# A change to a kernel

A Trainium2 kernel in raw Bass. Each change is traced through the code before it is run; then its result is given, and at the end why.

## The inputs

From the reference program:

~~~python
kernel_name = 'mk_decoder_postln_d1_seqx_r8_cbb2b7'
~~~

The reference program's inputs, by name, type and shape:

~~~text
x: float32 [32, 128, 128]
ctx_1024: float32 [32, 128, 128]
mask_Bx1xSxS2_bk1: bool [32, 1, 128, 128]
L0_attn_w_in: float32 [812, 128]
L0_attn_w_out: float32 [128, 256]
L0_attn_dt_bias: float32 [4]
L0_attn_D: float32 [4]
L0_xattn_Wq: float32 [128, 128]
L0_xattn_bq: float32 [128]
L0_xattn_Wk: float32 [128, 128]
L0_xattn_bk: float32 [128]
L0_xattn_Wv: float32 [128, 128]
L0_xattn_bv: float32 [128]
L0_xattn_Wo: float32 [128, 128]
L0_xattn_bo: float32 [128]
L0_ffn_gate_w: float32 [16, 128]
L0_ffn_gate_bias: float32 [16]
L0_ffn_Wg: float32 [16, 64, 128]
L0_ffn_Wu: float32 [16, 64, 128]
L0_ffn_Wd: float32 [16, 128, 64]
L0_ffn_Ws_g: float32 [128, 128]
L0_ffn_Ws_u: float32 [128, 128]
L0_ffn_Ws_d: float32 [128, 128]
~~~

## The kernel

This version passes the check below. Parts that the changes do not touch are left out, as marked.

~~~python
from contextlib import ExitStack
import concourse.bass as bass
from concourse import mybir
F32 = mybir.dt.float32
F32R = mybir.dt.float32r
BF16 = mybir.dt.bfloat16
U8 = mybir.dt.uint8
ALU = mybir.AluOpType
ACT = mybir.ActivationFunctionType
AX_X = mybir.AxisListType.X
P = 128
NSEQ = 32
GS = 4
NG = NSEQ // GS
GT = GS * P
D_INNER = 256
HEADS = 4
HD = D_INNER // HEADS
ROT = 32
PLAIN = P - ROT
SMALL = 3 * HEADS + ROT
# ... lines 22 to 24 left out
ROUND = 12582912.0
TWO_PI = 6.283185
# ... lines 27 to 38 left out
class Sem:
    def __init__(self, ctx, nc, name, n=1, by=1):
        self.sem = ctx.enter_context(nc.semaphore(name))
        self.n, self.by = n, by
    def prime(self, eng):
        eng.sem_inc(self.sem, 2 * self.n * self.by)
    def at(self, g, k=0):
        return (g * self.n + (2 * self.n + k + 1)) * self.by
class DmaSem:
    def __init__(self, ctx, nc, name, dmas=1):
        self.sem = [ctx.enter_context(nc.semaphore(f"{name}{k}")) for k in range(2)]
        self.step = 16 * dmas
    def prime(self, eng):
        for s in self.sem:
            eng.sem_inc(s, self.step)
    def at(self, g, par):
        return g * (self.step // 2) + self.step * (4 - par) // 2
# ... lines 56 to 61 left out
def bc(ap, shape):
    return ap.to_broadcast(shape)
def residual_dve(dve, g, bank, other, normed, done, passed, res, stats, mv, times=1.0):
    dve.wait_ge(normed.sem, normed.at(g - 1, 3))
    dve.scalar_tensor_tensor(res[:, :, :], other, times, bank[:, :].rearrange("p (b d) -> p b d", b=GS), ALU.mult, ALU.add)\
# ... lines 67 to 71 left out
    dve.sem_inc(passed, 1)
    for b in range(GS):
        dve.bn_aggr(mv[:, b, :], stats[:, b, :]).then_inc(done.sem, 1)
def normalise_pool(pool, g, res_ready, done, res, mv, rstd, norm_c, out, out_free=None):
    pool.wait_ge(res_ready.sem, res_ready.at(g, 2 * GS))
    pool.tensor_tensor(rstd[:, :], mv[:, :, 1], norm_c[:, 0, :], ALU.add).then_inc(done.sem, 1)
    pool.tensor_tensor(res[:, :, :], res[:, :, :], bc(mv[:, :, 0:1], [P, GS, P]), ALU.subtract).then_inc(done.sem, 1)
# ... lines 79 to 83 left out
    pool.tensor_tensor(out, res[:, :, :], bc(rstd[:, :, None], [P, GS, P]), ALU.mult).then_inc(done.sem, 1)
# ... lines 85 to 88 left out
def projection_tensors(ctx, nc, t):
    def sb(name, shape, dt=F32):
        return ctx.enter_context(nc.sbuf_tensor(name, shape, dt))
    def sem(name, n=1):
        return Sem(ctx, nc, name, n)
# ... lines 94 to 96 left out
    a.cin = sb("cin", [P, 2, GT])
    a.c_hl, a.xT_hl = sb("c_hl", [P, 2, GT], F32R), sb("xT_hl", [P, 2, GT], F32R)
    a.part = sb("q_part", [P, 3, GT], BF16), sb("k_part", [P, 3, GT], BF16)
    a.rest = sb("rest", [P, 2, GT])
    a.dram = [nc.dram_tensor(n, (2, NP, P, GT), BF16, kind="Internal").ap() for n in ("q_scratch", "k_scratch")]
# ... lines 102 to 108 left out
def inputs_hi(act, a, g, par, bank):
    act.wait_ge(a.d_c.sem[par], a.d_c.at(g, par))
    act.wait_ge(a.mm[1].sem, a.mm[1].at(g - 1))
    act.activation(a.c_hl[:, 0, :], a.cin[:, par, :], ACT.Copy).then_inc(a.a_c.sem, 1)
    act.wait_ge(a.p_x.sem, a.p_x.at(g))
    act.wait_ge(a.mm[0].sem, a.mm[0].at(g - 1))
    act.activation(a.xT_hl[:, 0, :], bank[:, :], ACT.Copy).then_inc(a.a_x.sem, 1)
def inputs_lo(dve, a, g, par, bank):
    dve.wait_ge(a.a_c.sem, a.a_c.at(g))
    dve.tensor_tensor(a.c_hl[:, 1, :], a.cin[:, par, :], a.c_hl[:, 0, :].bitcast(F32), ALU.subtract).then_inc(a.v_c.sem, 1)
    dve.wait_ge(a.a_x.sem, a.a_x.at(g))
    dve.tensor_tensor(a.xT_hl[:, 1, :], bank[:, :], a.xT_hl[:, 0, :].bitcast(F32), ALU.subtract).then_inc(a.v_x.sem, 1)
def parts_act(act, a, g, par, which, bank):
    act.wait_ge(a.mm[which].sem, a.mm[which].at(g))
    act.wait_ge(a.stored[which].sem[1 - par], a.stored[which].at(g - 1, 1 - par))
    act.activation(a.part[which][:, 0, :], bank[:, :], ACT.Identity, bias=a.bqk[:, which:which + 1]).then_inc(a.act[which].sem, 1)
    act.wait_ge(a.dve[which].sem, a.dve[which].at(g, 0))
    act.activation(a.part[which][:, 1, :], a.rest[:, which, :], ACT.Copy).then_inc(a.act[which].sem, 1)
def parts_dve(dve, a, g, which, bank):
    dve.wait_ge(a.act[which].sem, a.act[which].at(g, 0))
    dve.scalar_tensor_tensor(a.rest[:, which, :], bank[:, :], a.bqk[:, which:which + 1], a.part[which][:, 0, :],
                             ALU.add, ALU.subtract).then_inc(a.dve[which].sem, 1)
    dve.wait_ge(a.act[which].sem, a.act[which].at(g, 1))
    dve.tensor_tensor(a.part[which][:, 2, :], a.rest[:, which, :], a.part[which][:, 1, :], ALU.subtract)\
# ... lines 133 to 143 left out
def store_parts(sp, a, g, par, which):
# ... lines 145 to 147 left out
    for r, n, p in PAIRS:
        src = a.part[which][:, 0:n, :] if which else bc(a.part[which][:, p, None, :], [P, n, GT])
        sp.dma_start(a.dram[which][par, r:r + n].rearrange("r p t -> p r t"), src).then_inc(a.stored[which].sem[par], 16)
def mixer(nc, t, d, psum, a):
    with ExitStack() as ctx:
        def sb(name, shape, dt=F32):
            return ctx.enter_context(nc.sbuf_tensor(name, shape, dt))
        def sem(name, n=1, by=1):
            return Sem(ctx, nc, name, n, by)
        ident, ident32, norm_c = t["ident"], t["ident32"], t["norm_c"]
        xT = t["x2"]
        w_in = sb("w_in", [P, O_S + SMALL])
        w_feat = sb("w_feat", [P, 2, 4, P], F32R)
        w_z = sb("w_z", [P, 2, D_INNER], F32R)
        w_x = sb("w_x", [P, 2, D_INNER], F32R)
        w_dx = sb("w_dx", [P, 2, D_INNER], F32R)
        w_dx32 = sb("w_dx32", [P, D_INNER])
        w_out = sb("w_out", [P, 2, P])
        dt_bias = sb("dt_bias", [P, 2 * HEADS])
        d_skip = sb("d_skip", [P, HEADS])
# ... lines 168 to 174 stand in the diff
        ngate = sb("ngate", [P, NSEQ, HEADS])
        gamma = sb("gamma", [P, NSEQ, HEADS])
        beta = sb("beta", [P, NSEQ, HEADS])
        decay = sb("decay", [P, NSEQ, HEADS])
        alpha = sb("alpha", [P, NSEQ, HEADS])
        dec_hl = sb("dec_hl", [P, 2, NSEQ, HEADS])
        dec_r = sb("dec_r", [P, NSEQ, HEADS], F32R)
        half_dt = sb("half_dt", [P, NSEQ, HEADS])
        th = sb("th", [P, NSEQ, ROT])
        w_loaded, const = sem("w_loaded", 1, 16), sem("const")
        wprep = sem("wprep")
        xhl = sb("xhl", [P, 2, 2, GS, P + 1], F32R)
        turns = sb("turns", [P, GS, HEADS, 2, ROT])
        ang, whole, frac = sb("ang", [P, 2, GT]), sb("whole", [P, 2, GT]), sb("frac", [P, 2, GT])
        trig = sb("trig", [P, 2, GT])
        s_hi, s_lo = sem("x_hi"), sem("x_lo")
        s_coef, s_alpha = (ctx.enter_context(nc.semaphore(n)) for n in ("coefficients_pool", "alpha_ready"))
        s_turns, s_theta, s_ang = sem("turns_ready", 2), sem("theta_mm", 2), sem("ang_ready", 2)
# ... lines 193 to 205 stand in the diff
        s_o = sem("out_mm")
        c_rot = sb("c_rot", [P, 2, 2, 2, GT])
        s_zero = ctx.enter_context(nc.semaphore("x_zero_columns"))
        s_off = ctx.enter_context(nc.semaphore("c_rot_zeroed"))
        act_passed = ctx.enter_context(nc.semaphore("mixer_act_passed"))
        dve_passed = ctx.enter_context(nc.semaphore("mixer_dve_passed"))
        P0, P1, PX, PD, PG, PY0, PY1, PO = psum
        HALVES = (slice(0, NSEQ // 2), slice(NSEQ // 2, NSEQ))
        def angles(act, g):
            for k in range(2):
# ... lines 216 to 226 stand in the diff
            act.activation(xhl[:, par, 0, :, 1:], xT[:, bass.ds(g * GS, GS), :], ACT.Copy).then_inc(s_hi.sem, 1)
        def steps_of(pool, g):
            pool.wait_ge(s_theta.sem, s_theta.at(g - 1, 1))
            for cs in range(2):
                pool.tensor_tensor(turns[:, :, :, cs, :],
                                   bc(th[:, bass.ds(g * GS, GS), None, :], [P, GS, HEADS, ROT]),
                                   bc(half_dt[:, bass.ds(g * GS, GS), :, None], [P, GS, HEADS, ROT]),
# ... lines 234 to 245 stand in the diff
                              ALU.subtract)\
                .then_inc(s_lo.sem, 1)
# ... lines 248 to 254 stand in the diff
                                   upto[:, :], start=True, stop=True)
                mm.then_inc(s_theta.sem, 1)
        def features(pe, g, par, cs):
            pe.wait_ge(s_lo.sem, s_lo.at(g))
            freed = [(s_ang, 0), (s_ang, 1), (s_prod, 1), (s_prod, 3), (s_prod, 4), (s_prod, 5)]
            for c in cs:
                bank = (P0, P1)[c % 2]
                pe.wait_ge(freed[c][0].sem, freed[c][0].at(g, freed[c][1]))
                m = (P, P, PLAIN, PLAIN, P, P)[c]
                w = w_feat[:, :, c, 0:m] if c < 4 else w_z[:, :, (c - 4) * P:(c - 3) * P]
                for n, (i, v) in enumerate(((0, 0), (0, 1), (1, 0))):
                    mm = pe.matmul(bank[0:m, :], w[:, i, :], xhl[:, par, v, :, 1:], start=(n == 0), stop=(n == 2))
                mm.then_inc(s_feat.sem, 1)
        def coefficients(pool, half):
            seqs, n = HALVES[half], 7 * half
            dt, dec, hi, lo = soft[:, seqs, 0:4], decay[:, seqs, :], dec_hl[:, 0, seqs, :], dec_hl[:, 1, seqs, :]
            pool.tensor_tensor(dec, dec, dt, ALU.mult).then_inc(s_coef, 1)
            pool.wait_ge(s_coef, n + 1)
            pool.tensor_copy(dec_r[:, seqs, :], dec).then_inc(s_coef, 1)
            pool.tensor_tensor(gamma[:, seqs, :], gate[:, seqs, :], dt, ALU.mult).then_inc(s_coef, 1)
            pool.wait_ge(s_coef, n + 3)
            pool.tensor_copy(hi, dec_r[:, seqs, :].bitcast(F32)).then_inc(s_coef, 1)
            pool.tensor_tensor(ngate[:, seqs, :], dt, gamma[:, seqs, :], ALU.subtract).then_inc(s_coef, 1)
            pool.wait_ge(s_coef, n + 5)
            pool.tensor_tensor(lo, dec, hi, ALU.subtract).then_inc(s_coef, 1)
        def alphas(act, half):
            act.wait_ge(s_coef, 7 * half + 1)
            act.activation(alpha[:, HALVES[half], :], decay[:, HALVES[half], :], ACT.Exp).then_inc(s_alpha, 1)
        def betas(pool, half):
            seqs = HALVES[half]
            pool.wait_ge(s_alpha, half + 1)
            pool.tensor_tensor(beta[:, seqs, :], ngate[:, seqs, :], alpha[:, seqs, :], ALU.mult).then_inc(s_coef, 1)
        with ExitStack() as c1:
            small = c1.enter_context(nc.sbuf_tensor("small", [P, NSEQ, SMALL], F32))
            e8 = c1.enter_context(nc.sbuf_tensor("e8", [P, NSEQ, 2 * HEADS], F32))
            s8 = c1.enter_context(nc.sbuf_tensor("s8", [P, NSEQ, 2 * HEADS], F32))
            q8 = c1.enter_context(nc.sbuf_tensor("q8", [P, NSEQ, 2 * HEADS], F32))
            p8 = c1.enter_context(nc.sbuf_tensor("p8", [P, NSEQ, 2 * HEADS], F32))
            wqk = c1.enter_context(nc.sbuf_tensor("wqk", [P, 2, P], F32))
            s_att = c1.enter_context(nc.semaphore("att_weights"))
            BIASED, DONE = (18, 36), (35, 53)
            s_xt = [c1.enter_context(nc.semaphore(f"xt_loaded{g}")) for g in range(NG)]
            s_mm = c1.enter_context(nc.semaphore("small_mm"))
            s_ev = c1.enter_context(nc.semaphore("small_copied"))
            s_act = c1.enter_context(nc.semaphore("small_act"))
# ... lines 300 to 305 stand in the diff
            def _(sp):
                sp.dma_start(w_in[:, :], d["w_inT"]).then_inc(s_win, 16)
                for g in range(NG):
                    sp.dma_start(xT[:, g * GS:(g + 1) * GS, :], d["xT"][:, g * GT:(g + 1) * GT]
                                 .rearrange("p (b t) -> p b t", t=P)).then_inc(s_xt[g], 16)
                for dst, src in ((wqk[:, 0, :], d["Wq"]), (wqk[:, 1, :], d["Wk"]), (t["w_v"][:, :], d["Wv"]), (t["w_o"][:, :], d["Wo"]),
                                 (a.bqk[:, 0:1], d["bq"].rearrange("(p o) -> p o", o=1)),
                                 (a.bqk[:, 1:2], d["bk"].rearrange("(p o) -> p o", o=1)),
                                 (t["b_v"][:, :], d["bv"].partition_broadcast(P)), (t["b_o"][:, :], d["bo"].partition_broadcast(P))):
                    sp.dma_start(dst, src).then_inc(s_att, 16)
                sp.dma_start(a.cin[:, :, :], d["ctxT"][:, 0:2 * GT].rearrange("p (g t) -> p g t", t=GT)).then_inc(s_att, 16)
                sp.wait_ge(s_att, 9 * 16)
            @block.gpsimd
            def _(pool):
                for s in (s_ramp, s_turns):
                    s.prime(pool)
                pool.dma_start(dt_bias[:, 0:HEADS], d["dt_bias"].partition_broadcast(P)).then_inc(s_wl, 16)
# ... lines 323 to 335 left out
                    pool.memset(norm_c[:, k, :], value).then_inc(s_pool, 1)
                pool.wait_ge(s_pool, 5)
                pool.memset(scratch[:, :], 0.0).then_inc(s_pool, 1)
                pool.wait_ge(s_pool, 8)
                pool.affine_select(out=acausal[:, :], in_=scratch[:, :], compare_op=ALU.is_ge, fill=NEG, base=0,
                                   pattern=[[1, P]], channel_multiplier=-1).then_inc(s_pool, 1)
                pool.memset(c_rot[:, :, :, :, :], 0.0).then_inc(s_off, 1)
                pool.wait_ge(s_dve, DONE[0])
                steps_of(pool, 0)
                coefficients(pool, 0)
# ... lines 346 to 352 stand in the diff
                    pe.wait_ge(s_xt[g], 16)
                    if g >= 2:
                        pe.wait_ge(s_ev, g - 1)
                    for b in range(GS):
                        mm = pe.matmul(psum[g % 2][:, b * SMALL:(b + 1) * SMALL], xT[:, g * GS + b, :],
                                       w_in[:, O_S:], start=True, stop=True)
                    mm.then_inc(s_mm, 1)
                pe.wait_ge(s_ev, NG)
                pe.wait_ge(s_pool, 2)
                theta(pe, 0)
                pe.wait_ge(s_zero, 1)
# ... lines 364 to 371 stand in the diff
                    for g in range(half * NG // 2, (half + 1) * NG // 2):
                        act.wait_ge(s_mm, g + 1)
                        act.activation(small[:, g * GS:(g + 1) * GS, :], psum[g % 2][:, 0:GS * SMALL], ACT.Copy).then_inc(s_ev, 1)
                    act.wait_ge(s_ev, (half + 1) * NG // 2)
                    act.activation(th[:, seqs, :], small[:, seqs, 12:SMALL], ACT.Tanh).then_inc(s_act, 1)
                    act.activation(ngate[:, seqs, :], small[:, seqs, 8:12], ACT.Exp, scale=-1.0).then_inc(s_act, 1)
                    act.wait_ge(s_dve, BIASED[half])
                    act.activation(e8[:, seqs, :], soft[:, seqs, :], ACT.Abs).then_inc(s_act, 1)
                    act.wait_ge(s_act, 4 * half + 3)
                    act.activation(e8[:, seqs, :], e8[:, seqs, :], ACT.Exp, scale=-1.0).then_inc(s_act, 1)
                alphas(act, 0)
                angles(act, 0)
                sines(act, 0)
            @block.vector
            def _(dve):
                steps = [0]
                def link(ins):
# ... lines 389 to 396 stand in the diff
                    dve.memset(phase[64 * h + 32:64 * h + 64, :], 0.0)
                link(dve.memset(dt_bias[:, HEADS:], 0.0))
                split_lo(dve, 0, 0)
                dve.wait_ge(s_win, 16)
                dve.wait_ge(s_wl, 48)
                link(dve.tensor_tensor(w_dx32[:, :].rearrange("p (h e) -> p h e", h=HEADS),
                                       w_in[:, O_X:O_X + D_INNER].rearrange("p (h e) -> p h e", h=HEADS),
                                       bc(d_skip[:, :, None], [P, HEADS, HD]), ALU.mult))
                parts = [(w_feat[:, :, c, :].rearrange("p v (h r) -> p v h r", h=4), bc(w_in[:, None, o:o + ROT], [P, 4, ROT]))
                         for c, o in ((0, O_B), (1, O_C))]
                parts += [(w_feat[:, :, c, 0:PLAIN], w_in[:, o + ROT:o + P]) for c, o in ((2, O_B), (3, O_C))]
                parts += [(w_z[:, :, :], w_in[:, O_Z:O_Z + D_INNER]), (w_x[:, :, :], w_in[:, O_X:O_X + D_INNER]),
# ... lines 409 to 413 left out
                for w, src in parts:
                    dve.tensor_tensor(w[:, 1], src, w[:, 0].bitcast(F32), ALU.subtract).then_inc(s_dve, 1)
# ... lines 416 to 418 left out
                dve.tensor_tensor(a.wqk_hl[:, :, 1, :], wqk[:, :, :], a.wqk_hl[:, :, 0, :].bitcast(F32), ALU.subtract)
                for half, seqs in enumerate(HALVES):
                    u, e, s, q, p = (x[:, seqs, :] for x in (soft, e8, s8, q8, p8))
                    dve.wait_ge(s_ev, (half + 1) * NG // 2)
                    link(dve.tensor_tensor(u, small[:, seqs, 0:8], bc(dt_bias[:, None, :], [P, NSEQ // 2, 8]), ALU.add))
                    assert steps[0] == BIASED[half], steps
                    dve.wait_ge(s_act, 4 * half + 2)
                    link(dve.tensor_scalar(gate[:, seqs, :], ngate[:, seqs, :], 1.0, None, ALU.add))
                    link(dve.reciprocal(gate[:, seqs, :], gate[:, seqs, :]))
                    dve.wait_ge(s_act, 4 * half + 4)
                    link(dve.tensor_scalar(s, e, 2.0, None, ALU.add))
                    link(dve.reciprocal(q, s))
                    link(dve.tensor_tensor(s, e, q, ALU.mult))
                    link(dve.tensor_tensor(p, s, s, ALU.mult))
                    link(dve.tensor_scalar(q, p, 1.0 / 13, None, ALU.mult))
                    for k in range(5, 0, -1):
                        link(dve.scalar_tensor_tensor(q, q, 1.0 / (2 * k + 1), p, ALU.add, ALU.mult))
                    link(dve.scalar_tensor_tensor(q, q, 1.0, s, ALU.add, ALU.mult))
                    link(dve.tensor_scalar(p, u, 0.0, None, ALU.max))
                    link(dve.scalar_tensor_tensor(u, q, 2.0, p, ALU.mult, ALU.add))
                    link(dve.tensor_scalar(half_dt[:, seqs, :], soft[:, seqs, 0:4], 0.5, None, ALU.mult))
                    link(dve.tensor_scalar(decay[:, seqs, :], soft[:, seqs, 4:8], -1.0, -A_FLOOR, ALU.mult, ALU.min))
                    assert steps[0] == DONE[half], steps
                fractions(dve, 0)
# ... lines 443 to 453 stand in the diff
        x1 = t["x1"]
        s_x = DmaSem(ctx, nc, "x_in")
        s_res, s_x1 = t["x1_res"], t["x1_out"]
        block = ctx.enter_context(nc.Block())
        @block.sync
        def _(sp):
            for s in (s_x, a.d_c, *a.stored, *a.stacked[0], *a.stacked[1]):
                s.prime(sp)
            a.d_c.prime(sp)
            def group(g, par, left):
                sp.wait_ge(s_res.sem, s_res.at(g - 2, 0))
                sp.dma_start(xres[:, par, :, :], d["x"].rearrange("(b t) d -> t b d", t=P)[:, bass.ds(g * GS, GS), :])\
# ... lines 466 to 471 left out
        def _(act):
            for s in (a.a_c, a.a_x, *a.act):
                s.prime(act)
            def plain_hi(g, par):
                for k in range(2):
                    act.wait_ge(s_feat.sem, s_feat.at(g, 2 + k))
                    act.wait_ge(s_g.sem, s_g.at(g - 2, GS - 1))
                    act.activation(plain[:, par, k, 0, :], (P0, P1)[k][0:PLAIN, :], ACT.Copy).then_inc(s_hiz.sem, 1)
            def gates(g):
# ... lines 481 to 487 stand in the diff
                for b in range(GS):
# ... lines 489 to 494 stand in the diff
                        inputs_hi(act, a, 0, 0, P0)
                    if not left and b == 2:
                        parts_act(act, a, 0, 0, 1, P1)
                    if left and b == 1:
                        sines(act, g + 1)
                    if left and b == 2:
# ... lines 501 to 511 stand in the diff
            s_x1.prime(pool)
            def ramps(g, bs):
                for b in bs:
                    pool.wait_ge(s_dec.sem, s_dec.at(g, b - 2))
                    for v in range(2):
                        pool.tensor_tensor(ramp[:, b % 2, v, :, :], bc(upto[:, None, :], [P, HEADS, P]),
                                           bc(dec_hl[:, v, bass.ds(g * GS + b, 1), :].rearrange("p o h -> p (o h)")[:, :, None],
                                              [P, HEADS, P]), ALU.mult).then_inc(s_ramp.sem, 1)
            def group(g, par, left):
# ... lines 521 to 525 left out
                if left:
                    normalise_pool(pool, g, s_res, s_x1, res, mv, rstd, norm_c, x1[:, bass.ds(g * GS, GS), :])
# ... lines 528 to 533 left out
        def _(dve):
            for s in (s_res, a.v_c, a.v_x, *a.dve):
                s.prime(dve)
            def rotate(g, par):
                dve.wait_ge(s_g.sem, s_g.at(g - 2, GS - 1))
                dve.wait_ge(s_feat.sem, s_feat.at(g, 0))
                for k in range(2):
                    dve.wait_ge(s_trig.sem, s_trig.at(g, k))
                    dve.tensor_tensor(b_rot[:, par, k, :], P0[:, :], trig[:, k, :], ALU.mult).then_inc(s_prod.sem, 1)
                dve.wait_ge(s_feat.sem, s_feat.at(g, 1))
                for k in range(2):
                    dve.tensor_tensor(c_rot[0:64, par, k, 0, :], P1[0:64, :], trig[0:64, k, :], ALU.mult)
                    dve.tensor_tensor(c_rot[64:P, par, k, 1, :], P1[64:P, :], trig[64:P, k, :], ALU.mult).then_inc(s_prod.sem, 1)
            def plain_lo(g, par):
                for k in range(2):
# ... lines 549 to 570 stand in the diff
                for b in range(GS):
                    if b:
                        inputs_of(g, b)
                    dve.wait_ge(s_g.sem, s_g.at(g, b))
                    dve.wait_ge(s_exp.sem, s_exp.at(g, b))
                    dve.wait_ge(s_y.sem, s_y.at(g, b - 2))
                    dve.tensor_tensor(mix[:, b % 2, :, :], PG[:, :].rearrange("p (h t) -> p h t", h=HEADS),
                                      expo[:, b % 2, :, :], ALU.mult).then_inc(s_mix.sem, 1)
                    if left and b == 0:
                        fractions(dve, g + 1)
                    if not left and b == 0:
                        inputs_lo(dve, a, 0, 0, P0)
                    if not left and b == 2:
                        parts_dve(dve, a, 0, 1, P1)
                    if left and b == 1:
                        rotate(g + 1, 1 - par)
                    if left and b == 2:
# ... lines 588 to 599 stand in the diff
                dve.wait_ge(s_o.sem, s_o.at(g))
                dve.wait_ge(s_x.sem[par], s_x.at(g, par))
                residual_dve(dve, g, PO, xres[:, par, :, :], s_x1, s_res, dve_passed, res, stats, mv)
# ... lines 603 to 609 stand in the diff
        @block.tensor
        def _(pe):
            for s in (a.p_x, *a.mm):
                s.prime(pe)
            def front(g, par, b):
                pe.wait_ge(s_ramp.sem, s_ramp.at(g, 2 * b + 1))
                pe.wait_ge(s_exp.sem, s_exp.at(g, b - 1))
                for v in range(2):
# ... lines 618 to 625 stand in the diff
                                   w_x[:, v, :], start=(n == 0), stop=(n == 2))
                return mm
            def scores(g, par, b):
                tokens(par, b, 1).then_inc(s_xx.sem, 1)
                pe.wait_ge(s_mix.sem, s_mix.at(g, b - 1))
                tok = slice(b * P, (b + 1) * P)
                for n, (a, v) in enumerate(((0, 0), (0, 1), (1, 0))):
                    pe.matmul(PG[:, :], plain[:, par, 0, a, tok], bc(plain[:, par, 1, v, None, tok], [PLAIN, HEADS, P]),
                              start=(n == 0), stop=False, skip_group_check=True)
                for k in range(2):
                    mm = pe.matmul(PG[:, 2 * k * P:(2 * k + 2) * P], b_rot[:, par, k, tok], c_rot[:, par, k, :, tok],
                                   start=False, stop=True, skip_group_check=True)
                mm.then_inc(s_g.sem, 1)
            def first_scores(g, par):
                pe.wait_ge(s_prod.sem, s_prod.at(g, 5))
                scores(g, par, 0)
            def skip(g, par):
                for k in range(2):
                    pe.wait_ge(s_yg.sem, s_yg.at(g - 1, k))
                    for n, (a, v) in enumerate(((0, 0), (0, 1), (1, 0))):
                        pe.matmul((PY0, PY1)[k][:, :], w_dx[:, a, k * P:(k + 1) * P], xhl[:, par, v, :, 1:],
# ... lines 647 to 653 stand in the diff
                                   start=False, stop=True, skip_group_check=True)
                mm.then_inc(s_y.sem, 1)
            def group(g, par, left):
                if left:
# ... lines 658 to 664 stand in the diff
                    front(g, par, b)
                    back(g, b - 1)
                    scores(g, par, b)
                    if left and b < 3:
                        features(pe, g + 1, 1 - par, (2 * b - 2, 2 * b - 1))
                    if not left and b < 3:
                        project(pe, a, 0, 2 - b, (P1, P0)[b - 1])
                if left:
                    features(pe, g + 1, 1 - par, (4, 5))
                if left:
# ... lines 675 to 678 left out
                pe.wait_ge(s_yg.sem, s_yg.at(g, 1))
# ... lines 680 to 684 left out
                mm.then_inc(s_o.sem, 1)
# ... lines 686 to 689 left out
def attention(nc, t, d, psum, a, e):
# ... lines 691 to 693 left out
    with ExitStack() as ctx:
        def sb(name, shape, dt=F32):
            return ctx.enter_context(nc.sbuf_tensor(name, shape, dt))
        def sem(name, n=1, by=1):
            return Sem(ctx, nc, name, n, by)
        def raw(name):
            return ctx.enter_context(nc.semaphore(name))
# ... lines 701 to 707 left out
        q_stack, k_stack = sb("q_stack", [P, 2, 8, GT], BF16), sb("k_stack", [P, 2, 8, GT], BF16)
# ... lines 709 to 712 left out
        nmT = sb("nmT", [48, GT], BF16)
# ... lines 714 to 735 left out
        sp_passed, dve_passed, pe_passed = raw("att_sp_passed"), raw("att_dve_passed"), raw("att_pe_passed")
# ... lines 737 to 742 left out
        def _(sp):
# ... lines 744 to 746 left out
            def loads(g, par, first=False):
                if not first:
                    sp.wait_ge(p_v.sem, p_v.at(g - 2))
                    sp.dma_start(cin[:, par, :], d["ctxT"][:, bass.ds(g * GT, GT)]).then_inc(d_c.sem[par], 16)
                    sp.wait_ge(p_x.sem, p_x.at(g - 2))
                    sp.dma_start(xs[:, par, :, :], x1[:, bass.ds(g * GS, GS), :]).then_inc(d_xs.sem[par], 16)
                sp.wait_ge(a_mask.sem, a_mask.at(g - 2))
                sp.dma_start(mask8[:, par, :, :].bitcast(mybir.dt.int32), d["mask"].rearrange("b q k -> q b k")[:, bass.ds(g * GS, GS), :])\
                    .then_inc(d_mask.sem[par], 16)
            def stack(g, par, half, via, stored, dst, done):
                sp.wait_ge(stored.sem[par], stored.at(g, par))
                sp.sem_inc(sp_passed, 1)
# ... lines 759 to 763 left out
            def store_max(g, par, half):
                sp.wait_ge(a_mt.sem, a_mt.at(g, half))
                sp.sem_inc(sp_passed, 1)
# ... lines 767 to 817 left out
        def _(pool):
            g_x.prime(pool)
            g_out.prime(pool)
            def group(g, par, left):
                pool.wait_ge(v_res.sem, v_res.at(g - 1, 0))
                pool.tensor_tensor(xb[:, :, :], x1[:, bass.ds(g * GS, GS), :], bc(b_o[:, None, :], [P, GS, P]), ALU.add)\
                    .then_inc(g_x.sem, 1)
                if left:
                    normalise_pool(pool, g, v_res, g_out, res, mv, rstd, norm_c, x2[:, bass.ds(g * GS, GS), :])
# ... lines 827 to 843 left out
        def _(act):
# ... lines 845 to 848 left out
            def masks(g, par):
                act.wait_ge(d_mask.sem[par], d_mask.at(g, par))
                act.wait_ge(p_t.sem, p_t.at(g - 2, 4 * GS - 1))
                act.activation(mask[:, par, :, :], mask8[:, par, :, :], ACT.Copy).then_inc(a_mask.sem, 1)
            def exps(g, b):
                for u in range(UNITS):
                    act.wait_ge(p_t.sem, p_t.at(g, 4 * b + u))
                    act.wait_ge(p_u.sem, p_u.at(g, b - 2))
                    act.activation(prob[:, b % 2, u, :, :], (TT0, TT1)[u % 2][:, :], ACT.Exp, scale=XD ** -0.5)\
                        .then_inc(a_exp.sem, 1)
            def maxT(g, par, half):
# ... lines 860 to 862 left out
                act.activation(nmT[:, tok], PF[:, :].bitcast(BF16)[0:48, tok], ACT.Copy).then_inc(a_mt.sem, 1)
# ... lines 864 to 902 left out
        def _(dve):
# ... lines 904 to 908 left out
            def values(g, par, bank=PF):
                dve.wait_ge(p_v.sem, p_v.at(g))
                dve.wait_ge(p_u.sem, p_u.at(g - 2, GS - 1))
                for b in range(GS):
                    dst = v_d[:, par, b, :].rearrange("p (i c) -> p i c", i=UNITS)[:, :, 0:P]\
                        .rearrange("p i (c e) -> p i c e", e=4 * XD)[:, :, :, 0:XD]
                    dve.tensor_tensor(dst, bank[:, b * P:(b + 1) * P].rearrange("p (c i e) -> p i c e", c=4, i=4),
                                      b_v[:, :].rearrange("p (c i e) -> p i c e", c=4, i=4), ALU.add).then_inc(v_v.sem, 1)
# ... lines 917 to 922 left out
            def split_maxima(g, half):
                bs = slice(2 * half, 2 * half + 2)
                part = lambda r: npart[:, bs, :, r, :]
                of = lambda tile: tile[:, bs, :].rearrange("p b (j c) -> p b j c", j=2)
                dve.wait_ge(v_max.sem, v_max.at(g, 8 * half + 7))
                dve.wait_ge(p_mt.sem, p_mt.at(g - 1, half))
                dve.tensor_copy(part(0), of(nmax)).then_inc(v_split.sem, 1)
                dve.wait_ge(v_split.sem, v_split.at(g, 4 * half))
                dve.tensor_tensor(of(nrest), of(nmax), part(0), ALU.subtract).then_inc(v_split.sem, 1)
                dve.wait_ge(v_split.sem, v_split.at(g, 4 * half + 1))
                dve.tensor_copy(part(1), of(nrest)).then_inc(v_split.sem, 1)
                dve.wait_ge(v_split.sem, v_split.at(g, 4 * half + 2))
                dve.tensor_tensor(part(2), of(nrest), part(1), ALU.subtract).then_inc(v_split.sem, 1)
            def norm(g, b):
# ... lines 937 to 941 left out
                dve.tensor_tensor(ctxT[:, b, :], bank[:, 0:P], recip[:, b % 2, :], ALU.mult).then_inc(v_norm.sem, 1)
# ... lines 943 to 946 left out
            def group(g, par, left):
# ... lines 948 to 980 left out
                residual_dve(dve, g, PO, xb[:, :, :], g_out, v_res, dve_passed, res, stats, mv)
# ... lines 982 to 999 left out
        def _(pe):
# ... lines 1001 to 1024 left out
            def scores(g, par, b, u):
# ... lines 1026 to 1029 left out
                pe.matmul(bank[:, :], neg_i[:, :], bc(mask[:, par, b, None, :], [P, 4, P]), start=True, stop=False,
# ... lines 1031 to 1035 left out
            def scoresT(g, par, b, u):
# ... lines 1037 to 1040 left out
                pe.matmul(bank[:, :], mask[:, par, b, :], bc(neg_i[:, None, :], [P, 4, P]), start=True, stop=False,
# ... lines 1042 to 1066 left out
            def max_rows(g, half, freed):
                pe.wait_ge(v_split.sem, v_split.at(g, 4 * half + 3))
                pe.wait_ge(*freed)
                pe.sem_inc(pe_passed, 1)
# ... lines 1071 to 1135 left out
def expert_tensors(ctx, nc, t, psum):
    def sb(name, shape, dt=F32):
        return ctx.enter_context(nc.sbuf_tensor(name, shape, dt))
    def sem(name, n=1):
        return Sem(ctx, nc, name, n)
# ... lines 1141 to 1147 left out
    e.bias = sb("bias", [P, EXPERTS])
    e.spread = sb("spread", [32, CHUNKS, P], F32R)
    e.before = sb("before", [P, 4, 4])
    e.xT_hl = [sb("xT_hl_c0", [P, 2, GT], F32R)]
    e.cwT = [sb("cwT0", [32, GT], F32R)]
# ... lines 1153 to 1163 left out
    e.loaded, e.steps, e.dve_passed = (ctx.enter_context(nc.semaphore(n)) for n in
# ... lines 1165 to 1170 left out
def prepare_pool(pool, d, e, pick):
    w_raw, w_up, w_down, wg_raw, w_gate = (e.w_raw, e.w_up, e.w_down, e.wg_raw, e.w_gate)
    before, loaded, steps = e.before, e.loaded, e.steps
# ... lines 1174 to 1179 left out
    pool.dma_start(e.bias[:, :], d["gate_bias"].partition_broadcast(P)).then_inc(loaded, 16)
# ... lines 1181 to 1197 left out
    for k in range(2):
        pool.tensor_tensor(w_up[:, k, 1], w_raw[:, k], w_up[:, k, 0].bitcast(F32), ALU.subtract).then_inc(steps, 1)
    pool.tensor_tensor(w_gate[:, 1, :], wg_raw[:, :], w_gate[:, 0, :].bitcast(F32), ALU.subtract).then_inc(steps, 1)
def x2T_hi(act, e, g, par):
    act.wait_ge(e.p_x.sem, e.p_x.at(g))
    act.wait_ge(e.p_u.sem, e.p_u.at(g - 2, NC - 1))
    act.activation(e.xT_hl[par][:, 0, :], e.PF[:, :], ACT.Copy).then_inc(e.a_x.sem, 1)
def logit_tanh(act, e, g):
    act.wait_ge(e.p_l.sem, e.p_l.at(g))
    act.wait_ge(e.v_sc.sem, e.v_sc.at(g - 1, 0))
    act.activation(e.th16[:, :, :], e.PF[:, 0:GS * EXPERTS], ACT.Tanh, scale=0.5).then_inc(e.a_l.sem, 1)
def copy_weights(act, e, g, par):
    act.wait_ge(e.p_c.sem, e.p_c.at(g))
    act.wait_ge(e.p_w.sem, e.p_w.at(g - 2, CHUNKS - 1))
    act.activation(e.cwT[par][:, :], e.PF[0:32, :], ACT.Copy).then_inc(e.a_c.sem, 1)
def x2T_lo(dve, e, g, par):
    dve.wait_ge(e.a_x.sem, e.a_x.at(g))
    dve.tensor_tensor(e.xT_hl[par][:, 1, :], e.PF[:, :], e.xT_hl[par][:, 0, :].bitcast(F32), ALU.subtract).then_inc(e.v_x.sem, 1)
def expert_scores(dve, e, g):
    dve.wait_ge(e.a_l.sem, e.a_l.at(g))
    dve.wait_ge(e.v_sel.sem, e.v_sel.at(g - 1, 11))
    dve.tensor_scalar(e.score[:, :, :], e.th16[:, :, :], 0.5, 0.5, ALU.mult, ALU.add).then_inc(e.v_sc.sem, 1)
    dve.wait_ge(e.v_sc.sem, e.v_sc.at(g, 0))
    dve.wait_ge(e.v_grp.sem, e.v_grp.at(g - 1, 1))
    dve.tensor_tensor(e.biased[:, :, :], e.score[:, :, :], bc(e.bias[:, None, :], [P, GS, EXPERTS]), ALU.add)\
        .then_inc(e.v_sc.sem, 1)
def rank_groups(dve, e, g):
# ... lines 1225 to 1231 left out
    step(2, dve.tensor_tensor(e.sum2[:, :, :], e.hi2[:, :, :], e.lo2[:, :, :], ALU.add))
    step(3, dve.tensor_tensor(e.cross[:, :], e.hi2[:, :, 0], e.hi2[:, :, 1], ALU.add))
# ... lines 1234 to 1236 left out
    mine, other = bc(e.gsum[:, :, :, None], [P, GS, 4, 4]), bc(e.gsum[:, :, None, :], [P, GS, 4, 4])
    step(6, dve.tensor_tensor(e.above[:, :, :, :], other, mine, ALU.is_gt))
    step(7, dve.tensor_tensor(e.tie[:, :, :, :], other, mine, ALU.is_ge))
    step(8, dve.tensor_tensor(e.tie[:, :, :, :], e.tie[:, :, :, :], bc(e.before[:, None, :, :], [P, GS, 4, 4]), ALU.mult))
    step(9, dve.tensor_tensor(e.above[:, :, :, :], e.above[:, :, :, :], e.tie[:, :, :, :], ALU.max))
    step(10, dve.tensor_tensor(e.tie[:, :, :, 0:2], e.above[:, :, :, 0:2], e.above[:, :, :, 2:4], ALU.add))
    step(11, dve.tensor_tensor(e.rank[:, :, :], e.tie[:, :, :, 0], e.tie[:, :, :, 1], ALU.add))
    dve.wait_ge(e.v_sel.sem, e.v_sel.at(g - 1, 0))
    step(12, dve.tensor_scalar(e.penalty[:, :, :], e.rank[:, :, :], 2.0, -1.0e30, ALU.is_ge, ALU.mult))
def select_experts(dve, e, g):
# ... lines 1247 to 1250 left out
    step(0, dve.tensor_tensor(e.open_[:, :, 0:EXPERTS].rearrange("p b (q e) -> p b q e", q=4),
                              e.biased[:, :, :].rearrange("p b (q e) -> p b q e", q=4),
                              bc(e.penalty[:, :, :, None], [P, GS, 4, 4]), ALU.add))
    dve.sem_inc(e.dve_passed, 1)
# ... lines 1255 to 1258 left out
    dve.sem_inc(e.dve_passed, 1)
# ... lines 1260 to 1262 left out
def share_weights(dve, e, g):
# ... lines 1264 to 1267 left out
    step(11, dve.tensor_tensor(e.chosen[:, :, :], e.chosen[:, :, :], e.score[:, :, :], ALU.mult))
    step(12, dve.tensor_reduce(e.wsum[:, :], e.chosen[:, :, :], AX_X, ALU.add))
    step(13, dve.tensor_scalar(e.wsum[:, :], e.wsum[:, :], 1e-20, None, ALU.add))
    step(14, dve.reciprocal(e.wsum[:, :], e.wsum[:, :]))
    step(15, dve.scalar_tensor_tensor(e.cw[:, :, :], e.chosen[:, :, :], SCALE, bc(e.wsum[:, :, None], [P, GS, EXPERTS]),
                                      ALU.mult, ALU.mult))
    dve.wait_ge(e.p_c.sem, e.p_c.at(g - 1))
    step(16, dve.tensor_copy(e.cw_hl[:, :, 0, :], e.cw[:, :, :]))
    step(17, dve.tensor_tensor(e.cw_hl[:, :, 1, :], e.cw[:, :, :], e.cw_hl[:, :, 0, :].bitcast(F32), ALU.subtract))
# ... lines 1277 to 1294 left out
def experts(nc, t, d, out, psum, e):
    with ExitStack() as ctx:
        def sb(name, shape, dt=F32):
            return ctx.enter_context(nc.sbuf_tensor(name, shape, dt))
        def sem(name, n=1, by=1):
            return Sem(ctx, nc, name, n, by)
        def raw(name):
            return ctx.enter_context(nc.semaphore(name))
        w_up, w_down, spread, xT_hl, cwT = e.w_up, e.w_down, e.spread, e.xT_hl, e.cwT
        xT_hl.append(sb("xT_hl_c1", [P, 2, GT], F32R))
        cwT.append(sb("cwT1", [32, GT], F32R))
        xs = sb("xs_c", [P, 2, GS, P])
        sg = sb("sg", [P, 2, GT])
        gu = sb("gu", [P, 2, GT])
        hid = sb("hid", [P, NC, GT])
# ... lines 1310 to 1317 left out
        dve_passed = e.dve_passed
        GG, UU, WW, PF, PO = psum[0:2], psum[2:4], psum[4:6], psum[6], psum[7]
        block = ctx.enter_context(nc.Block())
        @block.sync
        def _(sp):
            d_x.prime(sp)
            sp.sem_inc(d_x.sem[0], 16)
            d_out.prime(sp)
            def load(g, par):
                sp.wait_ge(p_x.sem, p_x.at(g - 2))
                sp.dma_start(xs[:, par, :, :], x2[:, bass.ds(g * GS, GS), :]).then_inc(d_x.sem[par], 16)
            def group(g, par, left):
# ... lines 1330 to 1332 left out
                sp.dma_start(out.rearrange("(b t) d -> t b d", t=P)[:, bass.ds(g * GS, GS), :], normed[:, par, :, :])\
# ... lines 1334 to 1348 left out
        def _(act):
            a_s.prime(act)
            def silu(g, par, c):
# ... lines 1352 to 1354 left out
                act.activation(sg[:, k, :], GG[k][:, :], ACT.Silu).then_inc(a_s.sem, 1)
# ... lines 1356 to 1371 left out
        def _(dve):
            for s in (v_gu, v_hid, v_res):
                s.prime(dve)
            def hidden(g, par, c):
# ... lines 1376 to 1382 left out
                dve.tensor_tensor(dst, sg[:, k, :], UU[k][:, :], ALU.mult).then_inc(v_gu.sem, 1)
                if c:
                    dve.wait_ge(v_gu.sem, v_gu.at(g, c))
                    dve.wait_ge(p_w.sem, p_w.at(g, c - 1))
                    dve.tensor_tensor(hid[:, c, :], gu[:, k, :], WW[(c - 1) % 2][:, :], ALU.mult).then_inc(v_hid.sem, 1)
            def group(g, par, left):
# ... lines 1389 to 1404 left out
                residual_dve(dve, g, PO, x2[:, bass.ds(g * GS, GS), :], g_out, v_res, dve_passed, res, stats, mv, times=2.0)
# ... lines 1406 to 1458 left out
def build(nc, d, out):
    with ExitStack() as ctx:
        psum = [ctx.enter_context(nc.psum_tensor(f"bank{k}", [P, 512], F32)) for k in range(8)]
# ... lines 1462 to 1508 left out
~~~

## The check

Each version is built for the chip and then run in the instruction-level simulator with its race detector on. The run must end, and the outputs must be finite and agree with the reference within bounds. A version can fail by a data race, a semaphore race, a deadlock, NaN or inf, wrong values, a read of memory that it has not written, or a refusal by the build. The simulator fills memory that was never written with NaN and refuses most reads of bytes that still belong to an earlier tile.

## Change 1, to the kernel above

~~~diff
--- before.py
+++ after.py
@@ -168,7 +168,7 @@
         upto = sb("upto", [P, P])
         after = sb("after", [P, P], F32R)
         acausal = sb("acausal", [P, P], BF16)
-        phase = sb("phase", [P, 1])
+        phase, rounder = sb("phase", [P, 1]), sb("rounder", [P, 1])
         scratch = sb("scratch", [P, P])
         soft = sb("soft", [P, NSEQ, 2 * HEADS])
         gate = sb("gate", [P, NSEQ, HEADS])
@@ -193,13 +193,14 @@
         s_whole, s_frac, s_trig = sem("whole_ready", 2), sem("frac_ready", 2), sem("trig_ready", 2)
         s_feat = sem("feat_mm", 6)
         s_hiz = sem("feat_act", 4)
-        s_prod = sem("feat_dve", 8)
+        s_prod = sem("feat_dve", 6)
         s_ramp = sem("ramp_ready", 8)
         s_dec = sem("decay_mm", GS)
-        s_xx = sem("x_mm", GS)
+        s_x0, s_xx = sem("x_now_mm", GS), sem("x_mm", GS)
+        s_xg = sem("x_gamma", GS)
         s_g = sem("g_mm", GS)
         s_exp = sem("expo_ready", GS)
-        s_w = sem("w_ready", 3 * GS)
+        s_w = sem("w_ready", GS)
         s_mix = sem("mix_ready", GS)
         s_y = sem("y_mm", GS)
         s_yg = sem("y_gated", 2)
@@ -216,11 +217,14 @@
                 act.wait_ge(s_theta.sem, s_theta.at(g, k))
                 act.wait_ge(s_frac.sem, s_frac.at(g - 1, k))
                 act.activation(ang[:, k, :], (P0, P1)[k][:, :], ACT.Identity, bias=phase[:, 0:1]).then_inc(s_ang.sem, 1)
+            for k in range(2):
+                act.wait_ge(s_ang.sem, s_ang.at(g, k))
+                act.activation(whole[:, k, :], ang[:, k, :], ACT.Identity, bias=rounder[:, 0:1]).then_inc(s_whole.sem, 1)
         def sines(act, g):
             for k in range(2):
                 act.wait_ge(s_frac.sem, s_frac.at(g, k))
                 act.wait_ge(s_prod.sem, s_prod.at(g - 1, 3))
-                act.activation(trig[:, k, :], frac[:, k, :], ACT.Sin, scale=TWO_PI).then_inc(s_trig.sem, 1)
+                act.activation(trig[:, k, :], frac[:, k, :], ACT.Sin, scale=-TWO_PI).then_inc(s_trig.sem, 1)
         def split_hi(act, g, par):
             act.wait_ge(s_y.sem, s_y.at(g - 2, 3))
             act.sem_inc(act_passed, 1)
@@ -234,12 +238,10 @@
                                    ALU.mult).then_inc(s_turns.sem, 1)
         def fractions(dve, g):
             for k in range(2):
-                dve.wait_ge(s_ang.sem, s_ang.at(g, k))
-                dve.tensor_scalar(whole[:, k, :], ang[:, k, :], ROUND, -ROUND, ALU.add, ALU.add).then_inc(s_whole.sem, 1)
-            for k in range(2):
                 dve.wait_ge(s_whole.sem, s_whole.at(g, k))
                 dve.wait_ge(s_trig.sem, s_trig.at(g - 1, k))
-                dve.tensor_tensor(frac[:, k, :], ang[:, k, :], whole[:, k, :], ALU.subtract).then_inc(s_frac.sem, 1)
+                dve.scalar_tensor_tensor(frac[:, k, :], whole[:, k, :], ROUND, ang[:, k, :], ALU.subtract, ALU.subtract)\
+                    .then_inc(s_frac.sem, 1)
         def split_lo(dve, g, par):
             dve.wait_ge(s_hi.sem, s_hi.at(g))
             dve.tensor_tensor(xhl[:, par, 1, :, 1:], xT[:, bass.ds(g * GS, GS), :], xhl[:, par, 0, :, 1:].bitcast(F32),
@@ -248,7 +250,7 @@
         def theta(pe, g):
             pe.wait_ge(s_turns.sem, s_turns.at(g, 1))
             for k in range(2):
-                pe.wait_ge(s_prod.sem, s_prod.at(g - 1, 6 + k))
+                pe.wait_ge(s_hiz.sem, s_hiz.at(g - 1, 2 + k))
                 for b in range(GS):
                     mm = pe.matmul((P0, P1)[k][:, b * P:(b + 1) * P],
                                    turns[:, b, 2 * k:2 * k + 2, :, :].rearrange("p h c r -> p (h c r)"),
@@ -300,6 +302,7 @@
             s_dve = c1.enter_context(nc.semaphore("small_dve"))
             s_pool = c1.enter_context(nc.semaphore("mixer_consts"))
             s_wl = c1.enter_context(nc.semaphore("mixer_weights"))
+            s_round = c1.enter_context(nc.semaphore("rounder_set"))
             s_win = c1.enter_context(nc.semaphore("w_in_loaded"))
             block = c1.enter_context(nc.Block())
             @block.sync
@@ -346,7 +349,7 @@
                 betas(pool, 0)
             @block.tensor
             def _(pe):
-                for s in (s_theta, s_feat, s_dec, s_xx, s_g, s_y, s_o):
+                for s in (s_theta, s_feat, s_dec, s_x0, s_xx, s_g, s_y, s_o):
                     s.prime(pe)
                 pe.wait_ge(s_win, 16)
                 for g in range(NG):
@@ -364,8 +367,9 @@
                 features(pe, 0, 0, (0, 1))
             @block.scalar
             def _(act):
-                for s in (s_hi, s_hiz, s_exp, s_ang, s_trig):
+                for s in (s_hi, s_hiz, s_exp, s_ang, s_trig, s_whole, s_xg):
                     s.prime(act)
+                act.wait_ge(s_round, 1)
                 act.wait_ge(s_xt[0], 16)
                 split_hi(act, 0, 0)
                 for half, seqs in enumerate(HALVES):
@@ -389,8 +393,9 @@
                     steps[0] += 1
                     ins.then_inc(s_dve, 1)
                     dve.wait_ge(s_dve, steps[0])
-                for s in (s_lo, s_prod, s_w, s_mix, s_yg, s_whole, s_frac):
+                for s in (s_lo, s_prod, s_w, s_mix, s_yg, s_frac):
                     s.prime(dve)
+                dve.memset(rounder[:, :], ROUND).then_inc(s_round, 1)
                 dve.memset(xhl[:, :, :, :, 0:1].bitcast(F32), 0.0).then_inc(s_zero, 1)
                 for h in range(2):
                     dve.memset(phase[64 * h:64 * h + 32, :], 0.25)
@@ -443,11 +448,11 @@
         xres = sb("xres", [P, 2, GS, P])
         b_rot = sb("b_rot", [P, 2, 2, GT])
         plain = sb("plain", [PLAIN, 2, 2, 2, GT], F32R)
-        tz = sb("tz", [P, 2, 2, GT])
+        tz = sb("tz", [P, 2, GT])
         ramp = sb("ramp", [P, 2, 2, HEADS, P], F32R)
         expo = sb("expo", [P, 2, HEADS, P])
         mix = sb("mix", [P, 2, HEADS, P])
-        xg = sb("xg", [P, 2, D_INNER])
+        xg = sb("xg", [P, D_INNER])
         w_tok = sb("w_tok", [P, 2, D_INNER])
         y = sb("y", [P, 2, GT])
         res, stats, mv, rstd = t["res"], t["stats"], t["mv"], t["rstd"]
@@ -481,7 +486,13 @@
                 for k in range(2):
                     act.wait_ge(s_feat.sem, s_feat.at(g, 4 + k))
                     act.wait_ge(s_yg.sem, s_yg.at(g - 1, k))
-                    act.activation(tz[:, 0, k, :], (P0, P1)[k][:, :], ACT.Tanh, scale=0.5).then_inc(s_hiz.sem, 1)
+                    act.activation(tz[:, k, :], (P0, P1)[k][:, :], ACT.Silu).then_inc(s_hiz.sem, 1)
+            def inputs_of(g, b):
+                act.wait_ge(s_x0.sem, s_x0.at(g, b))
+                for h in range(HEADS):
+                    op = act.activation(xg[:, h * HD:(h + 1) * HD], PX[:, h * HD:(h + 1) * HD], ACT.Copy,
+                                        scale=gamma[:, bass.ds(g * GS + b, 1), h])
+                op.then_inc(s_xg.sem, 1)
             def group(g, par, left):
                 if left:
                     split_hi(act, g + 1, 1 - par)
@@ -489,6 +500,8 @@
                     act.wait_ge(s_dec.sem, s_dec.at(g, b))
                     act.wait_ge(s_mix.sem, s_mix.at(g, b - 2))
                     act.activation(expo[:, b % 2, :, :], PD[:, :], ACT.Exp).then_inc(s_exp.sem, 1)
+                    if b:
+                        inputs_of(g, b)
                     if left and b == 0:
                         angles(act, g + 1)
                     if not left and b == 0:
@@ -501,11 +514,14 @@
                         plain_hi(g + 1, 1 - par)
                 if left:
                     gates(g + 1)
+                    inputs_of(g + 1, 0)
                 else:
                     parts_act(act, a, 0, 0, 0, P0)
             alphas(act, 1)
             plain_hi(0, 0)
             gates(0)
+            act.wait_ge(s_coef, 14)
+            inputs_of(0, 0)
             pairs(act, group)
         @block.gpsimd
         def _(pool):
@@ -549,22 +565,15 @@
                     dve.wait_ge(s_hiz.sem, s_hiz.at(g, k))
                     dve.tensor_tensor(plain[:, par, k, 1, :], (P0, P1)[k][0:PLAIN, :], plain[:, par, k, 0, :].bitcast(F32),
                                       ALU.subtract).then_inc(s_prod.sem, 1)
-            def gates(g):
-                for k in range(2):
-                    dve.wait_ge(s_hiz.sem, s_hiz.at(g, 2 + k))
-                    dve.wait_ge(s_yg.sem, s_yg.at(g - 1, k))
-                    dve.scalar_tensor_tensor(tz[:, 1, k, :], tz[:, 0, k, :], 1.0, (P0, P1)[k][:, :], ALU.add, ALU.mult)\
-                        .then_inc(s_prod.sem, 1)
             def inputs_of(g, b):
                 dve.wait_ge(s_xx.sem, s_xx.at(g, b))
-                heads = lambda ap: ap.rearrange("p (h e) -> p h e", h=HEADS)
-                of = lambda co: bc(co[:, bass.ds(g * GS + b, 1), :].rearrange("p o h -> p (o h)")[:, :, None], [P, HEADS, HD])
-                dve.wait_ge(s_w.sem, s_w.at(g, 3 * b - 1))
-                dve.tensor_tensor(heads(xg[:, 0, :]), heads(PX[:, 0:D_INNER]), of(gamma), ALU.mult).then_inc(s_w.sem, 1)
-                dve.tensor_tensor(heads(xg[:, 1, :]), heads(PX[:, D_INNER:]), of(beta), ALU.mult).then_inc(s_w.sem, 1)
-                dve.wait_ge(s_w.sem, s_w.at(g, 3 * b + 1))
+                dve.wait_ge(s_xg.sem, s_xg.at(g, b))
                 dve.wait_ge(s_y.sem, s_y.at(g, b - 2))
-                dve.tensor_tensor(w_tok[:, b % 2, :], xg[:, 0, :], xg[:, 1, :], ALU.add).then_inc(s_w.sem, 1)
+                dve.sem_inc(dve_passed, 1)
+                for h in range(HEADS):
+                    op = dve.scalar_tensor_tensor(w_tok[:, b % 2, h * HD:(h + 1) * HD], PX[:, D_INNER + h * HD:D_INNER + (h + 1) * HD],
+                                                  beta[:, bass.ds(g * GS + b, 1), h], xg[:, h * HD:(h + 1) * HD], ALU.mult, ALU.add)
+                op.then_inc(s_w.sem, 1)
             def group(g, par, left):
                 if left:
                     split_lo(dve, g + 1, 1 - par)
@@ -588,12 +597,10 @@
                         plain_lo(g + 1, 1 - par)
                 dve.wait_ge(s_y.sem, s_y.at(g, 3))
                 dve.wait_ge(s_o.sem, s_o.at(g - 1))
-                dve.wait_ge(s_prod.sem, s_prod.at(g, 7))
+                dve.wait_ge(s_hiz.sem, s_hiz.at(g, 3))
                 for k in range(2):
-                    dve.scalar_tensor_tensor(y[:, k, :], tz[:, 1, k, :], 0.5, (PY0, PY1)[k][:, :], ALU.mult, ALU.mult)\
-                        .then_inc(s_yg.sem, 1)
-                if left:
-                    gates(g + 1)
+                    dve.tensor_tensor(y[:, k, :], tz[:, k, :], (PY0, PY1)[k][:, :], ALU.mult).then_inc(s_yg.sem, 1)
+                if left:
                     inputs_of(g + 1, 0)
                 else:
                     parts_dve(dve, a, 0, 0, P0)
@@ -603,7 +610,6 @@
             dve.wait_ge(s_off, 1)
             rotate(0, 0)
             plain_lo(0, 0)
-            gates(0)
             dve.wait_ge(s_coef, 14)
             inputs_of(0, 0)
             pairs(dve, group)
@@ -618,8 +624,8 @@
                     pe.matmul(PD[:, :], after[:, :], ramp[:, b % 2, v, :, :], start=(v == 0), stop=False)
                 pe.matmul(PD[:, :], ident[:, :], bc(acausal[:, None, :], [P, HEADS, P]), start=False, stop=True)\
                     .then_inc(s_dec.sem, 1)
-                pe.wait_ge(s_w.sem, s_w.at(g, 3 * b - 2))
-                tokens(par, b, 0)
+                pe.wait_ge(s_w.sem, s_w.at(g, b - 1))
+                tokens(par, b, 0).then_inc(s_x0.sem, 1)
             def tokens(par, b, shift):
                 for n, (a, v) in enumerate(((0, 0), (0, 1), (1, 0))):
                     mm = pe.matmul(PX[:, shift * D_INNER:(shift + 1) * D_INNER], xhl[:, par, a, b, 1 - shift:P + 1 - shift],
@@ -647,7 +653,7 @@
                                   start=(n == 0), stop=False, skip_group_check=True)
             def back(g, b):
                 pe.wait_ge(s_mix.sem, s_mix.at(g, b))
-                pe.wait_ge(s_w.sem, s_w.at(g, 3 * b + 2))
+                pe.wait_ge(s_w.sem, s_w.at(g, b))
                 for h in range(HEADS):
                     mm = pe.matmul((PY0, PY1)[h // 2][64 * (h % 2):64 * (h % 2) + 64, b * P:(b + 1) * P],
                                    w_tok[:, b % 2, h * HD:(h + 1) * HD], mix[:, b % 2, h, :],
@@ -658,7 +664,7 @@
                     theta(pe, g + 1)
                 else:
                     pe.wait_ge(s_x1.sem, s_x1.at(0, 3))
-                    pe.wait_ge(s_prod.sem, s_prod.at(g, 7))
+                    pe.wait_ge(s_hiz.sem, s_hiz.at(g, 3))
                     transpose_x1(pe, a, t, x1[:, 0:GS, :], P0)
                 skip(g, par)
                 for b in range(1, GS):
~~~

### Trace

1. Hunks in order.
- `rounder` [P,1] added beside `phase`.
- `s_prod` goes from 8 to 6 per group and `s_w` from 12 to 4. `s_x0` and `s_xg` are new, 4 each.
- `angles` also writes `whole` on ACT, and `sines` uses the negated scale.
- `fractions` becomes one DVE operation per k.
- `theta` waits on `s_hiz` 2+k instead of `s_prod` 6+k.
- `s_round` is new. The primes of `s_x0`, `s_whole` and `s_xg` are placed, and DVE memsets `rounder`.
- `tz` shrinks to [P,2,GT] and `xg` to [P,256].
- ACT `gates` uses Silu. ACT gains `inputs_of`, which reads PX columns 0:256.
- DVE loses `gates`, and its `inputs_of` now reads only PX 256:512.
- DVE's y product waits on `s_hiz` 3.
- PE `front` waits `s_w` b-1 and increments `s_x0`. `back` waits `s_w` b. The tail waits `s_hiz` 3.

2. Rounding values. `whole = ang + ROUND` in fp32 leaves 12582912 + round(ang). DVE forms (whole - ROUND) - ang, the negative of the old fraction. The `-TWO_PI` scale restores the sign, with |frac| at most 0.5. ScalarE's affine is one fused fp32 step, so the rounding trick survives. Values agree.

3. Is `rounder` written before its use? DVE does `memset(rounder...).then_inc(s_round, 1)`, and ACT waits `s_round` 1 before its first activation. DVE reaches that memset after primes only, so no cycle arises.

4. Reuse of `ang` and `whole`. In `angles`, ACT waits `s_frac.at(g-1,k)` for both k before either `whole` write, and DVE's fraction is the last reader of both buffers. The self-dependency inside ACT is covered by `act.wait_ge(s_ang.sem, s_ang.at(g, k))`. DVE reads `ang` after `s_whole`, which ACT raises after that wait.

5. Counts for `s_prod`: `b_rot` 2, `c_rot` 2 and `plain_lo` 2 give 6. The indices used are 1, 3, 4 and 5. `s_hiz` has 2 from `plain_hi` and 2 from `gates`. For `theta(0)`, `at(-1,2)` = -4+8+3 = 7 and `at(-1,3)` = 8, both met by the prime of 8. At g=1 the targets are 11 and 12, met by gates(0). With DVE `gates` gone, Silu is the last reader of P0 and P1, so `theta` waits for the right reader.

6. `tz` and y. ACT writes `tz[k]` after `s_yg.at(g-1,k)`, raised by DVE's product that reads it. DVE waits `s_hiz.at(g,3)`, which covers both Silus. Silu(z) equals 0.5·(tanh(z/2)+1)·z, the old product. The operands are one SBUF and one PSUM tensor, which is legal.

7. `s_w`: one increment per b, prime 8. `front(0,b=0)` waits `at(0,-1)` = 8, `front(0,1)` waits 9, `front(1,0)` waits 12, and `front(7,3)` waits 28+8+3 = 39. DVE's increment for b-1 follows its PX read and its wait for `s_xg`, so the whole of PX is free before `tokens(par,b,0)`. `xg` has a single slot. ACT rewrites it after `s_x0(b)`, which follows `s_w(b-1)`, which follows DVE's last read. `w_tok` keeps its `s_y.at(g, b - 2)` wait.

8. Coefficients on ACT. `gamma` comes from GpSimd. `act.wait_ge(s_coef, 14)` covers both halves: 7 increments each, the last being `betas`. `betas(1)` needs `s_alpha` 2, from `alphas(act, 1)` ahead of that wait. The scale slice `gamma[:, bass.ds(...,1), h]` is [P,1], as a per-partition scale requires; the same holds for `beta` on DVE.

9. Could the new ACT work close a cycle? At b=1 ACT waits `s_dec(1)`, then `s_x0(1)`. PE issues both in `front(1)`, needing only `s_w(0)`, `s_exp(0)` and ramps. PE's `back(0)` needs mix(0), which DVE issues before inputs_of(1). At b=2 `front(2)` needs `s_w(1)`, for which DVE needs `s_xx(1)` and `s_xg(1)`, both already issued. At the end of a group ACT's gates(g+1) needs `s_yg(g,k)`, which depends on `s_y(g,3)` and not on ACT's later input work. The line issuing the next group's `front(...,0)` is left out. No cycle shows in the printed lines.

10. What is ordered between ACT's PX read and PE's second write? PE runs, for b=1:
- `front`: `tokens(par, b, 0).then_inc(s_x0.sem, 1)`, writing PX[:,0:256];
- `back(g,0)`: waits `s_mix` and `s_w` of b=0;
- `scores`: `tokens(par, b, 1).then_inc(s_xx.sem, 1)`, writing PX[:,256:512], with no wait ahead of it in `scores`.
ACT, once `s_x0(1)` arrives, runs four activations reading PX[:,0:64] through PX[:,192:256]. PX is [P,512] F32, 2048 bytes, exactly one bank, and both sides use all four quadrants.

11. Does another wait close that gap? PE has no wait on `s_xg`. `s_w(0)` shows that the previous b was consumed, not this one. `s_mix(0)` depends on expo(0), earlier on ACT than inputs_of(1). So PE may write columns 256:512 while ACT reads 0:256. The Trainium skill's PSUM page says that a TensorE write and a ScalarE read of one bank and quadrant collide even at disjoint columns, and asks for guarding by bank × quadrant. Before the change DVE waited `s_xx`, raised after both token products, and `front` waited until DVE had read both halves, so this overlap could not occur.

12. Is it only a byte question? The bytes are disjoint and `start=True` clears bits, not data, so values stay right if only byte overlap is tested. The same shape repeats for b=2, 3 and each group. On DVE's side, `s_xg` and `s_xx` precede its PX read, so it meets neither party.

13. Space shrinks: `tz` frees 4096 bytes per partition and `xg` 1024, against one small tile.

14. Weighing: arithmetic, counts, slot reuse and waits hold where printed. The only fault found is the unordered ACT read and PE write in bank PX, opened by `s_x0`. The forecast is a race reported as a PSUM bank conflict. The residual doubt is whether the detector compares banks or only bytes.

Verdict before the run: it fails with a data race (chance of passing: 40 in 100).

### Result

The version failed with a data race.

~~~text
PsumBankConflict: PSUM bank conflict (core 0): Activation READ(bank2) and the earlier PE WRITE(bank2) both use PSUM bank 2, partitions 0-31, and nothing orders them: the earlier instruction is PE instruction #67 and engine Activation is only synchronized with PE instructions through #64.
Prior Instruction I-2063 :  PE Matmult out=[dt.float32@bank2_set+256:[[512, 128], [1, 256]]] in=[dt.float32r@w_x_set:[[512, 128], [1, 256]], dt.float32r@xhl_set+516:[[2064, 128], [1, 128]]] start_tensor_calc=False stop_tensor_calc=True tile_size=(128, 128) tile_position=(0, 0)  update:S[x_mm]++1
Current Instruction I-489 : ACT Activation wait:S[x_now_mm]>=9 out=[dt.float32@xg_set:[[256, 128], [1, 64]]] in=[dt.float32@bank2_set:[[512, 128], [1, 64]], 0, dt.float32@gamma_set:[[128, 128], [4, 1]], 0] func=ActivationFunctionType.Copy 
~~~

## Trying a fix

Steps 10 and 11 found this. `x_now_mm>=9` is `s_x0.at(0, 0)`: the Activation read of bank2 knows PE through #64, while PE's #67, updating `x_mm`, writes bank2 at +256. The read must wait for `s_xx`, raised after both products, for every b.

~~~diff
--- before.py
+++ after.py
@@ -489,5 +489,5 @@
                     act.activation(tz[:, k, :], (P0, P1)[k][:, :], ACT.Silu).then_inc(s_hiz.sem, 1)
             def inputs_of(g, b):
-                act.wait_ge(s_x0.sem, s_x0.at(g, b))
+                act.wait_ge(s_xx.sem, s_xx.at(g, b))
                 for h in range(HEADS):
                     op = act.activation(xg[:, h * HD:(h + 1) * HD], PX[:, h * HD:(h + 1) * HD], ACT.Copy,
~~~

`s_xx.at(g, b)` covers both token products, and the next write to the bank waits for `s_w`, which follows `s_xg`. The new risk is a cycle. PE reaches `scores(b)` after `back(g, b - 1)`, which needs mix and w_tok of b-1, both fed by earlier ACT work. For b=0, `first_scores` needs only `plain_lo`. Its call for the next group likely stands in left-out lines, where DVE already waits for `s_xx`. A hidden later fault remains possible. Chance of passing: 88 in 100.

The patched version passed the check.

The run confirms that ordering ACT's read after `s_xx` clears the report without a deadlock; nothing was run on a chip. The patch cures the fault and gives up overlap of the gamma products with `back` and the second product. `s_x0` is left without a waiter. "must wait for `s_xx`" is too strong: PE could wait for `s_xg` before the second product. The place of the next group's call of `first_scores` was a guess at left-out lines.

## Why change 1 failed

The deciding rule is from the Trainium skill's PSUM page: different engines must be ordered per bank and 32-partition quadrant, even at disjoint columns. Before the change DVE's `inputs_of` waited for `s_xx` before it read either half of PX, and `front` waited until both reads were done.

A chip would be open to harm. The page gives `PSUM_COLLISION` and mostly wrong read data when the two accesses coincide; whether they coincide here is not run.

The trace in hindsight. The forecast was right, by the real cause; steps 10 and 11 decided it and hold. Steps 10 and 12 name b=1, 2 and 3, whereas the report falls on b=0 of group 0, where `first_scores` waits only for `s_prod.at(g, 5)` before it calls `scores`. Step 14's doubt is settled: this checker compares banks, and here reported disjoint columns. Step 9 rested partly on left-out lines for the next group's front. The patched version's pass shows no deadlock there with ACT waiting for `s_xx`; the failing version's own freedom from deadlock is not run.

To carry over. When a read of part of a PSUM bank moves to another engine or is given an earlier semaphore, check every access that another engine makes to that bank and quadrant, disjoint columns included, for an order against the read.
